# A change to a kernel

A Trainium2 kernel in raw Bass. Each change is traced through the code before it is run; then its result is given, and at the end why.

## The inputs

From the reference program:

~~~python
kernel_name = 'mk_gnn_ffn_d2_gnn_r32_84ba40'
~~~

The reference program's inputs, by name, type and shape:

~~~text
x: float32 [3125, 256]
src: int32 [50000]
dst: int32 [50000]
edge_attr_3: float32 [50000, 3]
edge_weight: float32 [50000]
L0_gnn_weight: float32 [256, 256]
L0_gnn_learnable_diag: float32 [256]
L0_gnn_bias: float32 [256]
L0_ffn_gate_w: float32 [256, 16]
L0_ffn_gate_b: float32 [16]
L0_ffn_w1: float32 [16, 256, 512]
L0_ffn_b1: float32 [16, 512]
L0_ffn_w2: float32 [16, 512, 256]
L0_ffn_b2: float32 [16, 256]
L0_ffn_gamma: float32 [256]
L0_ffn_beta: float32 [256]
L1_gnn_W: float32 [256, 256]
L1_gnn_a_src: float32 [8, 32]
L1_gnn_a_dst: float32 [8, 32]
L1_gnn_edge_W: float32 [256, 3]
L1_gnn_edge_b: float32 [256]
L1_gnn_bias: float32 [256]
L1_ffn_W1: float32 [256, 1024]
L1_ffn_b1: float32 [1024]
L1_ffn_Wg: float32 [1024, 8]
L1_ffn_bg: float32 [8]
L1_ffn_Wd: float32 [8, 1024, 256]
L1_ffn_bd: float32 [8, 256]
~~~

## The kernel

This version passes the check below. Parts that the changes do not touch are left out, as marked.

~~~python
import concourse.bass as bass
from concourse import mybir
from concourse.alu_op_type import AluOpType as ALU
from contextlib import ExitStack, contextmanager
F32 = mybir.dt.float32
I32 = mybir.dt.int32
BF16 = mybir.dt.bfloat16
ACT = mybir.ActivationFunctionType
AX = mybir.AxisListType.X
P = 128
N = 3125
C = 256
KC = C // P
# ... lines 14 to 16 left out
EP, EJ = 125, 400
EW = EP // 16 * 16
G = 4
GE = G * P
NG = (E + NT * (GE - 1)) // GE
UE, GU, UQ = 2 * P, 2, G // 2
NU = (E + NT * (UE - 1)) // UE
NUG = (NU + GU - 1) // GU
assert NU == NUG * GU
H, D = 8, 32
# ... lines 27 to 34 left out
BG = 4
NB = (NUG + BG - 1) // BG
BC, BU = BG * G, BG * GU
# ... lines 38 to 40 left out
class Chain:
    def __init__(self, eng, sem):
        self.eng, self.sem, self.base, self.n = eng, sem, 0, 0
# ... lines 44 to 47 left out
    def turn(self, i, per):
# ... lines 49 to 54 left out
class Pool_:
# ... lines 56 to 61 left out
    def sem(self, name):
        sem = self.nc.alloc_semaphore(f"{self.tag}_{name}")
        self.ctx.callback(spent.append, sem)
        return sem
# ... lines 66 to 70 left out
def bc(ap, at, n):
    shape = list(ap.shape)
    ap = ap.unsqueeze(at)
    return ap.broadcast_to(shape[:at] + [n] + shape[at:])
# ... lines 75 to 112 left out
def window_columns(link, V, cst, w, size, window, wide):
# ... lines 114 to 122 left out
    link(V.tensor_scalar(wide[:, 0, :], cst["ones"][:], at[:, 0:1], None, ALU.mult))
    return V.tensor_scalar(wide[:, 1, :], cst["ones"][:], start[:, 0:1], None, ALU.mult)
# ... lines 125 to 128 left out
def plan_edges(nc, a, A, cst, ek, rec1, tab1, mtab, mask, seen, buckets, starts, gbs, ewz, x, s_x, mean, scale, unsorted, dump):
    K = NT
    count, before = a.sb("count", [P, 2, K]), a.sb("before", [P, K])
    src, dst, nxt = (a.sb(m, [P, EJ], I32) for m in ("src", "dst", "nxt"))
# ... lines 133 to 136 left out
    wide = [a.sb(f"wide{k}", [P, 2, P]) for k in range(3)]
# ... lines 138 to 146 left out
    s_edge, s_over, s_act, s_std, s_wide, s_row, s_seen = (
        a.sem(m) for m in ("edge", "over", "act", "std", "wide", "row", "seen"))
    s_wn, s_bias, s_turned, s_enc, s_zero, s_split, s_out = (
        a.sem(m) for m in ("wn", "bias", "turned", "enc", "zero", "split", "out"))
    s_src, s_dst, s_in, s_next, s_falls, s_fell, s_clear, s_keys, s_of, s_pos, s_none = (
        a.sem(m) for m in ("src", "dst", "in", "next", "falls", "fell", "clear", "keys", "of", "pos", "none"))
    full = (NT - 1) * P
    with nc.Block() as block:
        @block.scalar
        def _(act):
# ... lines 157 to 160 left out
            act.wait_ge(s_src, 16)
            nc.scalar.copy(rec1[:EP, :, 0], src[:EP]).then_inc(s_of, 1)
# ... lines 163 to 184 left out
            nc.scalar.activation(scale[:], square[:], ACT.Sqrt, bias=eps[:, 0:1], scale=1.0 / C).then_inc(s_std, 1)
# ... lines 186 to 204 left out
        def _(dve):
            link, V = Chain(dve, s_chain), nc.vector
            of = [ek[k][:EP] for k in range(2)]
            dve.wait_ge(s_src, 16)
            link(V.tensor_scalar(part[:EP], src[:EP], 7, None, ALU.arith_shift_right))
# ... lines 210 to 248 left out
            window_columns(link, V, cst, w, GE, cst["ip"][:, 0:1], wide[0]).then_inc(s_wide, 1)
            dve.wait_ge(s_sums, 2)
            dve.wait_ge(s_wide, 1)
            window_ends(link, V, total_ps[1], w, UE)
            window_columns(link, V, cst, w, UE, cst["ip"][:, 0:1], wide[1]).then_inc(s_wide, 1)
            dve.wait_ge(s_wide, 2)
            window_columns(link, V, cst, w, UE, later[:, 0:1], wide[2]).then_inc(s_wide, 1)
# ... lines 256 to 262 left out
            link(V.reciprocal(scale[:], scale[:]))
        @block.tensor
        def _(pe):
# ... lines 266 to 282 left out
            for k, (to, at, rows) in enumerate(((0, 0, NG), (1, 0, P), (1, P, NU - P))):
                pe.wait_ge(s_wide, k + 1)
                for m in range(2):
                    last = nc.tensor.transpose(row_ps[to][:, m * 2 * P + at:m * 2 * P + at + rows], wide[k][0:rows, m, :],
# ... lines 287 to 289 left out
        def _(sp):
            last = (EP - 1) * EJ
            sp.dma_start(src[:EP], A["src"].rearrange("(p j) -> p j", p=EP)).then_inc(s_src, 16)
# ... lines 293 to 322 left out
def order_edges(nc, a, cst, rec, table, mask, seen, unsorted):
# ... lines 324 to 327 left out
    before, count, total, base = (a.sb(m, [P, NT]) for m in ("before", "count", "total", "base"))
# ... lines 329 to 334 left out
    with nc.Block() as block:
        @block.vector
        def _(dve):
            with guarded(dve, only_if):
                link, V = Chain(dve, s_chain), nc.vector
                for d, (shift, K) in enumerate(digits):
# ... lines 341 to 347 left out
                    link(V.tensor_tensor(m, bc(digit[:EP], 1, K), bc(cst["iota"][:EP, 0:K], 2, EJ), ALU.is_equal))
# ... lines 349 to 361 left out
                    link(V.tensor_tensor(s, s, bc(base[:EP, 0:K], 2, EJ), ALU.add))
# ... lines 363 to 404 left out
def message_rows(nc, a, A, cst, n, tab1, starts, buckets, gbs, dump, mtab, etab, segtab, ix1, penn, wts, s_w1, s_wts,
                 x, mean, scale, agg):
    H8 = H
# ... lines 408 to 418 left out
    fields, left = [a.sb(f"fields{s}", [P, BC, PF], BF16) for s in range(2)], a.sb("left", [P, BC, 3])
    rcb = [a.sb(f"rcb{s}", [P, BC, 32], BF16) for s in range(2)]
    prep = a.sb("prep", [P, BC, H8], BF16)
# ... lines 422 to 427 left out
    p_cnt, p_line = p_end[:, P:P + BC], p_end[:, 2 * P:2 * P + P // 2].bitcast(BF16)
    (s_chain, s_ix, s_hot, s_turned, s_hott, s_eth, s_mm, s_rw, s_id, s_go, s_fields, s_rcb, s_rct, s_place, s_prep,
     s_line, s_seg, s_back, s_isend, s_cnt, s_penn, s_clear, s_lines) = (a.sem(m) for m in (
         "chain", "ix", "hot", "turned", "hott", "eth", "mm", "rw", "id", "go", "fields", "rcb", "rct", "place", "prep",
         "line", "seg", "back", "isend", "cnt", "penn", "clear", "lines"))
    s_shift, s_n, s_agg, s_here, s_sum, s_took, s_bias, s_blank = (
        a.sem(m) for m in ("shift", "n", "agg", "here", "sum", "took", "bias", "blank"))
# ... lines 435 to 450 left out
    with nc.Block() as block:
        @block.sync
        def _(sp):
# ... lines 454 to 488 left out
            store_seg(NB - 1)
# ... lines 490 to 496 left out
            for k in range(2):
                sp.wait_ge(s_segst[k], 16 * ((NB - k + 1) // 2))
        @block.vector
        def _(dve):
            link, V = Chain(dve, s_chain), nc.vector
            def records(t):
# ... lines 503 to 508 left out
                V.tensor_tensor(of_unit, of_unit, bc(nbucket[:, gs[0] * GU:(gs[-1] + 1) * GU], 2, UQ),
# ... lines 510 to 533 left out
            def hots(g):
# ... lines 535 to 537 left out
                V.tensor_tensor(et[g % ES][:, 0:G * P].rearrange("p (q d) -> p q d", q=G), bc(cst["iota"][:], 1, G),
                                bc(rows[:, g % SR, :, 1], 2, P), ALU.is_equal).then_inc(s_hot, 1)
            def messages(g):
# ... lines 541 to 543 left out
                V.tensor_tensor(rw[g % RS][:, :, 0:C], p_m[g % 2][:], bc(rows[:, g % SR, :, 6], 2, C), ALU.mult).then_inc(s_rw, 1)
# ... lines 545 to 553 left out
            def counts(t):
                w = len(groups(t)) * G
                dve.wait_ge(s_cnt, t + 1)
                V.tensor_scalar(penn[:, t * BC:t * BC + w], p_cnt[:, 0:w], -1.0, BIG, ALU.add, ALU.mult).then_inc(s_penn, 1)
            def own_rows():
                V.tensor_tensor(shift[:], mean[:], scale[:], ALU.mult).then_inc(s_shift, 1)
                for i in range(OWN):
                    V.tensor_scalar(n[:, i, :], x[:, i, :], mean[:, i:i + 1], scale[:, i:i + 1], ALU.add, ALU.mult).then_inc(s_n, 1)
            def homes(g):
# ... lines 563 to 566 left out
                V.tensor_tensor(hott[g % 2][:], bc(cst["iota"][:], 1, G), bc(low[:, g % 2], 2, P),
# ... lines 568 to 608 left out
        def _(pe):
            T = nc.tensor
            def turn(g):
# ... lines 612 to 665 left out
            for g in range(AHEAD):
                turn(g)
            pe.wait_ge(s_n, NT)
            for g in range(NUG):
                t = g // BG
                products(g)
                if g + AHEAD < NUG:
                    turn(g + AHEAD)
# ... lines 674 to 682 left out
        def _(act):
# ... lines 684 to 692 left out
            def replicate(t):
# ... lines 694 to 699 left out
                S.copy(prep[:, 0:w, :], bc(flat(t)[:, :, 1], 2, H8)).then_inc(s_prep, 1)
# ... lines 701 to 703 left out
                S.copy(rcb[t % 2][:, 0:w, 0:3 * PF].rearrange("p c (i f) -> p c i f", f=PF),
                       bc(fields[t % 2][:, 0:w, :], 2, 3)).then_inc(s_rcb, 1)
# ... lines 706 to 726 left out
            for i in range(OWN, NT):
                S.activation(n[:, i, :], x[:, i, :], ACT.Identity, bias=shift[:, i:i + 1],
                             scale=scale[:, i:i + 1]).then_inc(s_n, 1)
# ... lines 730 to 743 left out
        def _(pool):
# ... lines 745 to 749 left out
            for g in range(NUG):
# ... lines 751 to 753 left out
                pool.sem_inc(s_go, 1)
# ... lines 755 to 761 left out
HW = H * (D + 1)
HR = C + H
HN = C + H
HP = C + 2 * H
# ... lines 766 to 779 left out
class Norm:
# ... lines 781 to 803 left out
    def scale(self, dve, link, V, c):
# ... lines 805 to 809 left out
def nodes0(nc, a, cst, wts, s_wts, x, n, agg, ntab, logits):
    two = range(2)
    xs, xt = [a.sb(f"xs{s}", [P, C]) for s in two], [a.sb(f"xt{s}", [P, C]) for s in two]
    nn, xg = [a.sb(f"nn{s}", [P, TB, C]) for s in two], [a.sb(f"xg{s}", [P, C]) for s in two]
    p_t, p_o, p_g = ([a.ps(f"{m}{s}", [P, 512]) for s in two] for m in ("p_t", "p_o", "p_g"))
# ... lines 815 to 818 left out
    s_store = [a.sem(f"store{s}") for s in two]
    AHEAD, BEHIND = 2, 8
    with nc.Block() as block:
        @block.sync
        def _(sp):
# ... lines 824 to 827 left out
            for k in two:
                sp.wait_ge(s_store[k], 16 * ((TURNS - k + 1) // 2))
        @block.vector
        def _(dve):
# ... lines 832 to 842 left out
            def normalized(c):
                norm.scale(dve, link, V, c)
# ... lines 845 to 849 left out
            def take(c):
                dve.wait_ge(s_l, (c + 1) * TB)
                V.tensor_tensor(logits[:, c * TB:(c + 1) * TB, :], p_l[:, 0:TB * E0].rearrange("p (t e) -> p t e", e=E0),
                                bc(wts["bg"][:], 1, TB), ALU.add).then_inc(s_took, 1)
# ... lines 854 to 870 left out
        def _(pe):
            T = nc.tensor
            def turn(i):
# ... lines 874 to 906 left out
            turn(0)
            for i in range(NT + BEHIND):
                if i + 1 < NT:
                    turn(i + 1)
# ... lines 911 to 939 left out
def gate(nc, tag, cst, logits, K, keys, weights):
    ranks = len(weights)
    with ExitStack() as ctx:
# ... lines 943 to 946 left out
        with nc.Block() as block:
            @block.vector
            def _(dve):
                link, V = Chain(dve, s_chain), nc.vector
                link(V.tensor_scalar(rev[:], cst["iota"][:, 0:K], -1.0, float(K), ALU.mult, ALU.add))
                for r in range(ranks):
                    key = keys[:, r * NT:(r + 1) * NT]
                    link(V.tensor_reduce(top[r][:], logits[:], AX, ALU.max))
                    link(V.tensor_tensor(eq[:], logits[:], bc(top[r][:], 2, K), ALU.is_equal))
                    link(V.tensor_tensor(eq[:], eq[:], bc(rev[:], 1, NT), ALU.mult))
                    link(V.tensor_reduce(key, eq[:], AX, ALU.max))
                    link(V.tensor_scalar(key, key, -1.0, float(K), ALU.mult, ALU.add))
                    if r < ranks - 1:
                        link(V.tensor_tensor(eq[:], bc(cst["iota"][:, 0:K], 1, NT), bc(key, 2, K), ALU.is_equal))
# ... lines 961 to 967 left out
                else:
                    V.tensor_tensor(logits[:], logits[:], bc(top[0][:], 2, K), ALU.subtract).then_inc(s_arg, 1)
# ... lines 970 to 973 left out
            def _(act):
                act.wait_ge(s_arg, 1)
                to = top[1] if ranks == 2 else logits
                nc.scalar.activation(to[:], to[:], ACT.Exp).then_inc(s_exp, 1)
def route(nc, a, cst, keys, ranks, K, S, experts, gather_at, scatter_at, first_load=None):
# ... lines 979 to 982 left out
    before, count, groups, ends, base = (a.sb(m, [P, K]) for m in ("before", "count", "groups", "ends", "base"))
# ... lines 984 to 993 left out
    with nc.Block() as block:
# ... lines 995 to 1005 left out
        def _(dve):
            link, V = Chain(dve, s_chain), nc.vector
            link(V.tensor_tensor(mask[:], bc(keys[:], 1, K), bc(cst["iota"][:, 0:K], 2, J), ALU.is_equal))
# ... lines 1009 to 1022 left out
            link(V.tensor_tensor(seen, seen, bc(base[:], 2, J), ALU.add))
# ... lines 1024 to 1031 left out
            for i in range(PARTS):
# ... lines 1033 to 1035 left out
                link(V.tensor_tensor(to[:, :, 0, :], bc(cst["iota"][:, 0:S], 1, JP), bc(slot[:, js], 2, S), ALU.is_equal))
                link(V.tensor_tensor(to[:, :, 1, :], to[:, :, 0, :], bc(column[:, js], 2, S), ALU.mult))
                link(V.tensor_scalar(to[:, :, 2, :], to[:, :, 0, :], cst["ip"][:, 0:1], None, ALU.mult))
                V.tensor_tensor(hot[i % 2][:], bc(cst["iota"][:], 1, JP), bc(lane[:, js], 2, P), ALU.is_equal).then_inc(s_hot, 1)
            link(V.tensor_tensor(cmp, bc(cst["iota"][0:1, 0:S], 2, K), bc(ends[0:1], 1, S), ALU.is_ge))
# ... lines 1041 to 1063 left out
def run_experts(nc, a, cst, tiles, count, experts, gather_at, scatter_at, rows_table, w1, b1t, FC, w2, b2, func, ytable,
                ready, extra):
    RS = 3
    two, slots = range(2), range(RS)
    HB = (FC * P + 511) // 512
    rows, ys = [a.sb(f"rows{s}", [P, C]) for s in slots], [a.sb(f"ys{s}", [P, C]) for s in slots]
    xt, ht = [a.sb(f"xt{s}", [P, C]) for s in two], [a.sb(f"ht{s}", [P, FC, P]) for s in two]
    turned, y = [a.ps(f"turned{s}", [P, 512]) for s in two], [a.ps(f"y{s}", [P, 512]) for s in two]
    hidden = [a.ps(f"hidden{s}", [P, HB * 512]) for s in two]
    s_turned, s_xt, s_hidden, s_ht, s_y, s_ys, s_go, s_own1, s_bias, s_own2 = (
        a.sem(m) for m in ("turned", "xt", "hidden", "ht", "y", "ys", "go", "own1", "bias", "own2"))
    s_rows, s_out = ([a.sem(f"{m}{s}") for s in slots] for m in ("rows", "out"))
    own1, own2 = a.sb("own1", [P, KC, FC * P]), a.sb("own2", [P, FC, C])
    bias = [a.sb(f"bias{s}", [P, FC]) for s in two]
    s_extra = a.sem("extra")
    with nc.Block() as block:
        @block.gpsimd
        def _(pool):
            def gather(t):
                if t >= RS:
                    pool.wait_ge(s_turned, t - RS + 1)
                    pool.sem_inc(s_go, 1)
# ... lines 1086 to 1088 left out
            def scatter(t):
                pool.wait_ge(s_ys, t + 1)
                pool.sem_inc(s_go, 1)
# ... lines 1092 to 1143 left out
        def _(pe):
            T = nc.tensor
            def turn(t):
# ... lines 1147 to 1172 left out
            turn(0)
            turn(1)
            first_products(0)
            for t in range(tiles):
                if t + 1 < tiles:
                    first_products(t + 1)
                if t + 2 < tiles:
                    turn(t + 2)
# ... lines 1181 to 1204 left out
def last_experts(nc, a, cst, tiles, experts, gather_at, scatter_at, table, w2, b2, out, s_w2, s_old):
    RS, YS = 6, 3
    two = range(2)
    half = FC1 // 2
    rows, ys = [a.sb(f"rows{s}", [P, HT]) for s in range(RS)], [a.sb(f"ys{s}", [P, C]) for s in range(YS)]
    ht, own2, part = [a.sb(f"ht{s}", [P, FC1, P]) for s in two], [a.sb(f"own2{s}", [P, FC1, C]) for s in two], a.sb("part", [P, C])
    turned, y = [a.ps(f"turned{s}", [P, FC1, P]) for s in two], [a.ps(f"y{s}", [P, 512]) for s in two]
    s_turned, s_ht, s_y, s_ys, s_go, s_own2, s_part = (a.sem(m) for m in ("turned", "ht", "y", "ys", "go", "own2", "part"))
    s_rows, s_out = ([a.sem(f"{m}{s}") for s in range(k)] for m, k in (("rows", RS), ("out", YS)))
    with nc.Block() as block:
        @block.gpsimd
        def _(pool):
            def gather(t):
                if t >= RS:
                    pool.wait_ge(s_ys, t - RS + 1)
                    pool.sem_inc(s_go, 1)
# ... lines 1221 to 1223 left out
            def scatter(t):
                pool.wait_ge(s_ys, t + 1)
                pool.sem_inc(s_go, 1)
# ... lines 1227 to 1273 left out
        def _(pe):
            T = nc.tensor
            def turn(t):
# ... lines 1277 to 1293 left out
            turn(0)
            for t in range(tiles):
                if t + 1 < tiles:
                    turn(t + 1)
                products(t)
        @block.scalar
        def _(act):
            S = nc.scalar
            def copy_rows(t):
                for k in two:
# ... lines 1304 to 1310 left out
def nodes1(nc, a, cst, A, wts, s_wts, x, n_table, ytable, wt, hparts, hdram, acc):
    two = range(2)
    got = [[a.sb(f"got{r}{c}", [P, TB, C])[:] for c in range(TURNS)] for r in two]
    got.append([acc[:, c * TB:(c + 1) * TB, 0:C] for c in range(TURNS)])
    n2 = [a.sb(f"n2{s}", [P, TB, C]) for s in two]
    w, av, minus = a.sb("w", [P, KC, HP]), a.sb("av", [P, 2, C]), a.sb("minus", [P, P], BF16)
    tmp, none = a.sb("tmp", [P, KC, C]), a.sb("none", [P, HR])
    xt = [a.sb(f"xt{s}", [P, C]) for s in two]
# ... lines 1319 to 1323 left out
    (s_av, s_chain, s_none, s_pw, s_w, s_wa, s_shift, s_n, s_t, s_xt, s_o, s_row, s_first, s_less, s_second, s_left,
     s_third, s_zero, s_clear, s_minus) = (a.sem(m) for m in (
         "av", "chain", "none", "pw", "w", "wa", "shift", "n", "t", "xt", "o", "row", "first", "less", "second", "left",
         "third", "zero", "clear", "minus"))
    s_got, s_out = [a.sem(f"got{c}") for c in range(TURNS)], [a.sem(f"out{s}") for s in range(4)]
    with nc.Block() as block:
        @block.sync
        def _(sp):
# ... lines 1332 to 1335 left out
            def store(i):
                sp.wait_ge(s_row, i + 1)
                sp.dma_start(hdram[i * P:(i + 1) * P], row[i % 4][:, H:HP]).then_inc(s_out[i % 4], 16)
# ... lines 1339 to 1350 left out
        def _(dve):
# ... lines 1352 to 1361 left out
            def update(c):
                norm.scale(dve, link, V, c)
# ... lines 1364 to 1370 left out
            def offsets(c):
                again.scale(dve, link, V, c)
# ... lines 1373 to 1376 left out
            V.tensor_scalar(minus[:], cst["ident"][:], -1.0, None, ALU.mult).then_inc(s_minus, 1)
            dve.wait_ge(s_av, 32)
            dve.wait_ge(s_w, 1)
            for k, to in ((0, w[:, :, H + C:HP]), (1, w[:, :, 0:H])):
                link(V.tensor_tensor(tmp[:], w[:, :, H:H + C], bc(av[:, k, :], 1, KC), ALU.mult))
                link(V.tensor_reduce(to, tmp[:].rearrange("p k (h d) -> p k h d", d=D), AX, ALU.add))
# ... lines 1383 to 1392 left out
        def _(pe):
            T = nc.tensor
            def turn(i):
# ... lines 1396 to 1410 left out
            def less_first(i):
# ... lines 1412 to 1415 left out
                T.matmul(p_less[i % 2][:, 0:HN], minus[:], hparts[:, i, 0, :], start=False, stop=True).then_inc(s_less, 1)
            def less_second(i):
# ... lines 1418 to 1421 left out
                T.matmul(p_left[0][:, 0:HN], minus[:], hparts[:, i, 0, :], start=False, stop=False)
                T.matmul(p_left[0][:, 0:HN], minus[:], hparts[:, i, 1, :], start=False, stop=True).then_inc(s_left, 1)
# ... lines 1424 to 1428 left out
            pe.wait_ge(s_minus, 1)
            turn(0)
            for i in range(NT + 2):
                if i % TB < TB - 1 and i + 1 < NT:
                    turn(i + 1)
# ... lines 1434 to 1439 left out
                if i % TB == TB - 1 and i + 1 < NT:
                    turn(i + 1)
        @block.scalar
        def _(act):
            S = nc.scalar
            def apply(i):
# ... lines 1446 to 1450 left out
                S.activation(n2[c % 2][:, b, :], x[:, i, :], ACT.Identity, bias=again.mean[:, i:i + 1],
                             scale=again.t0[:, i:i + 1]).then_inc(s_n, 1)
# ... lines 1453 to 1470 left out
            def clear(i):
                S.copy(acc[:, i, :], none[:]).then_inc(s_clear, 1)
            act.wait_ge(s_pw, 1)
            S.copy(w[:, :, H:H + C], p_w[:]).then_inc(s_w, 1)
# ... lines 1475 to 1535 left out
def hidden1(nc, a, cst, A, x, acc, front):
    w2, b2b, logits, s_w2, table = (front[m] for m in ("w2", "b2b", "logits", "s_w2", "table"))
    two = range(2)
    RS, half = 3, FC1 // 2
    w1, b1t = a.sb("w1", [P, KC, F1]), a.sb("b1t", [P, FC1])
    n, hr = [a.sb(f"n{s}", [P, CT, C]) for s in two], [a.sb(f"hr{s}", [P, CT, half * P]) for s in range(RS)]
    den, part = a.sb("den", [P, NT, H]), [a.sb(f"part{s}", [P, C]) for s in two]
    flat, wg, bg = a.sb("flat", [FC1, P]), a.sb("wg", [P, FC1, E1]), a.sb("bg", [P, E1])
    bi = a.sb("bi", [P, C])
    xt, ht = [a.sb(f"xt{s}", [P, KC, CT * P]) for s in two], [a.sb(f"ht{s}", [P, CT * P]) for s in two]
    flip = [a.sb(f"flip{s}", [E1, CT * P]) for s in two]
    p_t, p_h, p_r = ([a.ps(f"{m}{s}", [P, 512]) for s in two] for m in ("p_t", "p_h", "p_r"))
# ... lines 1548 to 1552 left out
    s_kept = [a.sem(f"kept{s}") for s in range(RS)]
    def tiles(c):
        return range(c * CT, min(c * CT + CT, NT))
    def wide(c):
        return len(tiles(c)) * P
    with nc.Block() as block:
        @block.sync
        def _(sp):
# ... lines 1561 to 1573 left out
            def store_units(m):
                lo, hi, at = tiles(m // 2)[0], tiles(m // 2)[-1] + 1, m % 2 * half * P
                sp.wait_ge(s_hr, (m + 1) * half)
                sp.dma_start(table[lo * P:hi * P, at:at + half * P].rearrange("(t p) f -> p t f", p=P),
                             hr[m % RS][:, 0:hi - lo, :]).then_inc(s_kept[m % RS], 16)
# ... lines 1579 to 1586 left out
            for k in range(RS):
                sp.wait_ge(s_kept[k], 16 * ((2 * CTURNS - k + RS - 1) // RS))
        @block.vector
        def _(dve):
            link, V = Chain(dve, s_chain), nc.vector
            sums = acc[:].rearrange("p t (h d) -> p t h d", d=D + 1)
            def node(i):
                to = part[i % 2]
                link(V.tensor_tensor(to[:].rearrange("p (h d) -> p h d", d=D), sums[:, i, :, 0:D],
                                     bc(den[:, i, :], 2, D), ALU.mult))
# ... lines 1597 to 1599 left out
            def normalized(c):
                norm.scale(dve, link, V, c)
# ... lines 1602 to 1605 left out
            def units_back(j):
                c, m, f = j // FC1, j // half, j % half
                dve.wait_ge(s_back, j + 1)
                if f == 0 and m >= RS:
                    dve.wait_ge(s_kept[m % RS], 16 * (m // RS))
                V.tensor_copy(hr[m % RS][:, 0:len(tiles(c)), f * P:(f + 1) * P],
                              p_r[j % 2][:, 0:wide(c)].rearrange("p (t m) -> p t m", m=P)).then_inc(s_hr, 1)
            link(V.tensor_scalar(den[:], sums[:, :, :, D], 1e-10, None, ALU.max))
            link(V.reciprocal(den[:], den[:]))
            dve.wait_ge(s_bi, 16)
            for c in two:
# ... lines 1617 to 1632 left out
            link(V.tensor_tensor(logits[:], p_l[:, 0:NT * E1].rearrange("p (t e) -> p t e", e=E1), bc(bg[:], 1, NT), ALU.add))
        @block.tensor
        def _(pe):
            T = nc.tensor
            def turn(i):
# ... lines 1638 to 1644 left out
            def hidden(j):
# ... lines 1646 to 1649 left out
                for k in range(KC):
                    last = T.matmul(p_h[j % 2][:, 0:wide(c)], w1[:, k, f * P:(f + 1) * P], xt[c % 2][:, k, 0:wide(c)],
# ... lines 1652 to 1661 left out
            def gates(j):
# ... lines 1663 to 1666 left out
                T.matmul(p_g[0:E1, 0:wide(c)], wg[:, f, :], ht[j % 2][:, 0:wide(c)], start=(f == 0),
# ... lines 1668 to 1676 left out
            for i in tiles(0):
                turn(i)
            for j in range(CTURNS * FC1):
                c, f = j // FC1, j % FC1
                hidden(j)
                if c + 1 < CTURNS and f >= 3 and f - 3 < len(tiles(c + 1)):
                    turn(tiles(c + 1)[f - 3])
# ... lines 1684 to 1687 left out
                    back(c - 1)
            turn_units(CTURNS * FC1 - 1)
            gates(CTURNS * FC1 - 1)
            back(CTURNS - 1)
        @block.scalar
        def _(act):
            S = nc.scalar
            def copy_turned(i):
                c, b = i // CT, i % CT
                act.wait_ge(s_t, i + 1)
                if c >= 2 and b == 0:
                    act.wait_ge(s_h, (c - 1) * FC1)
                S.copy(xt[c % 2][:, :, b * P:(b + 1) * P], p_t[i % 2][:, 0:C].rearrange("p (k m) -> p k m", k=KC)).then_inc(s_xt, 1)
            def units(j):
                c, f = j // FC1, j % FC1
                act.wait_ge(s_h, j + 1)
                if j >= 2:
                    act.wait_ge(s_back, j - 1)
                    act.wait_ge(s_g, j - 1)
                S.activation(ht[j % 2][:, 0:wide(c)], p_h[j % 2][:, 0:wide(c)], ACT.Gelu, bias=b1t[:, f:f + 1]).then_inc(s_ht, 1)
            def flips(c):
                act.wait_ge(s_g, (c + 1) * FC1)
                if c >= 2:
                    act.wait_ge(s_l, c - 1)
                S.copy(flip[c % 2][:, 0:wide(c)], p_g[0:E1, 0:wide(c)]).then_inc(s_flip, 1)
            act.wait_ge(s_b1, 1)
            S.copy(b1t[:], p_l[:, 0:FC1]).then_inc(s_bt, 1)
            act.wait_ge(s_bt, 1)
            norm.root(act, S, 0)
            norm.root(act, S, 1)
            for i in tiles(0):
                copy_turned(i)
            for j in range(CTURNS * FC1):
                c, f = j // FC1, j % FC1
                units(j)
                if c and f == 0:
                    flips(c - 1)
                if f == CT + 2 and c + 2 < CTURNS:
                    norm.root(act, S, c + 2)
                if c + 1 < CTURNS and f >= 3 and f - 3 < len(tiles(c + 1)):
                    copy_turned(tiles(c + 1)[f - 3])
            flips(CTURNS - 1)
def split(link, V, parts, rest, src):
    link(V.tensor_copy(parts[0], src))
    link(V.tensor_tensor(rest, src, parts[0], ALU.subtract))
    link(V.tensor_copy(parts[1], rest))
    link(V.tensor_tensor(rest, rest, parts[1], ALU.subtract))
    link(V.tensor_copy(parts[2], rest))
def attention(nc, a, cst, etab, segtab, ewz, ix1, penn, gb, keep, hparts, hdram, acc, spare):
    RS, SE, TS = 12, 10, 4
    two = range(2)
    LAG = 7
    BK = BU + 1
    ids, turns = a.sb("ids", [P, NB * BU + 1]), [a.sb(f"turns{s}", [P, H * BK + 1], BF16) for s in two]
    minus = a.sb("minus", [P, P])
    tops, ahead = (a.sb(m, [P, H, BK], BF16) for m in ("tops", "ahead"))
    hz = [a.sb(f"hz{s}", [P, ET], BF16) for s in range(SE)]
    seg = [a.sb(f"seg{s}", [P, 2, P], BF16) for s in two]
    hot = [a.sb(f"hot{s}", [P, G, P]) for s in two]
    rows = a.sb("rows", [P, RS, G, HR])
    enc = [a.sb(f"enc{s}", [P, G, C]) for s in two]
    al = [a.sb(f"al{s}", [P, BC, H]) for s in two]
    run, back = a.sb("run", [P, P]), a.sb("back", [P, P], BF16)
    ntop = [a.sb(f"ntop{s}", [P, H, BK], BF16) for s in two]
    fall = [a.sb(f"fall{s}", [P, H]) for s in two]
    total = [a.sb(f"total{s}", [P, HW])[:] for s in two] + [lent[:, 0:HW] for lent in spare]
    ex = [a.sb(f"ex{s}", [P, BC, H]) for s in two]
    msg = [a.sb(f"msg{s}", [P, G, HW]) for s in two]
    p_h = a.ps("p_h", [P, G, C])
    p_z = a.ps("p_z", [P, G, C])
# ... lines 1758 to 1768 stand in the diff
    def hot_of(g, q):
        return hz[g % SE][:, q * P:(q + 1) * P]
    def hott_of(g, q):
        return hz[g % SE][:, (G + q) * P:(G + q + 1) * P]
    with nc.Block() as block:
        @block.sync
        def _(sp):
            for g in range(NUG):
                t = g // BG
                if g % BG == 0:
                    w = len(groups(t)) * G * H
                    if t >= 2:
                        sp.wait_ge(s_rb, t - 1)
                    sp.dma_start(seg[t % 2][0:w], segtab[t, 0:w]).then_inc(s_seg[t % 2], 16)
                if g >= SE:
                    sp.wait_ge(s_wide, g - SE + 1)
                    sp.wait_ge(s_edge, (g - SE) // BG + 1)
                sp.dma_start(hz[g % SE][:], etab[g]).then_inc(s_hz[g % SE], 16)
        @block.gpsimd
        def _(pool):
            for g in range(NUG):
                if g >= RS:
                    pool.wait_ge(s_msg, g - RS + 1)
                for q in range(G):
                    nc.gpsimd.indirect_dma_start(
                        rows[:, g % RS, q, :], None, hdram,
                        bass.IndirectOffsetOnAxis(ap=ix1[:, g, q:q + 1], axis=0)).then_inc(s_rows[g % RS], 16)
        @block.tensor
        def _(pe):
            T = nc.tensor
            own = {}
            def own_tiles(g):
                own[g] = []
                for u in range(g * GU, (g + 1) * GU):
                    b = pe.value_load(gb[0:1, u:u + 1], min_val=0, max_val=NT - 1)
                    own[g].append(hparts[:, bass.ds(b, 1), :, :].rearrange("p a k c -> p (a k) c"))
            def encoders(g):
                pe.wait_ge(s_hz[g % SE], 16 * (g // SE + 1))
                if g:
                    pe.wait_ge(s_enc, g)
                for i in range(G // 2):
                    last = T.matmul(p_z[:, 2 * i:2 * i + 2, :], hz[g % SE][:, 2 * G * P:ET], ewz[:, 2 * i:2 * i + 2, :],
                                    start=True, stop=True)
                last.then_inc(s_z, 1)
            def destinations(g):
                if g:
                    pe.wait_ge(s_prod, g)
                for q in range(G):
                    for k in range(3):
                        last = T.matmul(p_h[:, q, :], hott_of(g, q), own[g][q // UQ][:, k, H:HN], start=(k == 0), stop=(k == 2))
                last.then_inc(s_h, 1)
# ... lines 1820 to 1825 stand in the diff
                        last = T.matmul(p_adst[:, c * H:(c + 1) * H], hott_of(g, q), own[g][q // UQ][:, k, 0:H],
                                        start=(g % BG == 0 and q == 0 and k == 0), stop=False)
                last.then_inc(s_adst, 1)
            def sources(t):
                gs = groups(t)
                w, at = len(gs) * G, slice(gs[0] % RS, gs[0] % RS + len(gs))
                for g in gs:
                    pe.wait_ge(s_rows[g % RS], 16 * G * (g // RS + 1))
                T.matmul(p_adst[:, 0:w * H].rearrange("p (c h) -> p c h", h=H), cst["ident"][:],
                         rows[:, at, :, C:HR].rearrange("p g q h -> p (g q) h"), start=False, stop=True).then_inc(s_src, 1)
            def line(t):
                w = len(groups(t)) * G * H
                pe.wait_ge(s_al, t + 1)
                if t:
                    pe.wait_ge(s_ex, t)
                T.transpose(p_line[0:w, 0:P], al[t % 2][:].rearrange("p c h -> p (c h)")[:, 0:w],
                            cst["ident"][:]).then_inc(s_line, 1)
            def turn_back(t):
                w = len(groups(t)) * G * H
                pe.wait_ge(s_rb, t + 1)
                T.transpose(p_back[:, 0:w], run[0:w, :], cst["ident"][0:w, 0:w]).then_inc(s_back, 1)
            def tops(t):
                pe.wait_ge(s_backc, t + 1)
                w = len(groups(t)) * G
                T.matmul(a_top[:, 0:w * H].rearrange("p (c h) -> p c h", h=H), cst["identb"][:],
                         bc(penn[:, t * BC:t * BC + w], 2, H), start=True, stop=False)
                for g in groups(t):
                    for q in range(G):
                        c = g % BG * G + q
                        last = T.matmul(a_top[:, c * H:(c + 1) * H], hot_of(g, q), back[:, c * H:(c + 1) * H],
                                        start=False, stop=(c + 1 == w))
                last.then_inc(s_top, 1)
            def edge_tops(t):
                w = len(groups(t)) * G * H
                pe.wait_ge(s_minus, 1)
                pe.wait_ge(s_new, t + 1)
                T.matmul(a_edge[:, 0:w], minus[:], al[t % 2][:].rearrange("p c h -> p (c h)")[:, 0:w], start=True, stop=False)
                for g in groups(t):
                    for q in range(G):
                        c = g % BG * G + q
                        last = T.matmul(a_edge[:, c * H:(c + 1) * H], hott_of(g, q), ntop[t % 2][:, :, g % BG * GU + q // UQ + 1],
                                        start=False, stop=((c + 1) * H == w))
                last.then_inc(s_edge, 1)
            def sums(g):
                pe.wait_ge(s_msg, g + 1)
                pe.wait_ge(s_wide, g + 1)
                pe.wait_ge(s_weight, g + 1)
                for u in range(g * GU, (g + 1) * GU):
                    if u >= 2:
                        pe.wait_ge(s_add, u - 1)
                    for r in range(UQ):
                        q = u % GU * UQ + r
                        last = T.matmul(p_acc[u % 2][:, 0:HW], hot[g % 2][:, q, :], msg[g % 2][:, q, :],
                                        start=(r == 0), stop=(r == UQ - 1))
                    last.then_inc(s_acc, 1)
            own_tiles(0)
            encoders(0)
            destinations(0)
            for s in range(NUG + LAG + 3):
                t, j = s // BG, s % BG
                if j == 0 and 0 < t <= NB:
                    line(t - 1)
                if j == 1 and 0 < t <= NB:
                    tops(t - 1)
                if s < NUG:
                    offsets(s)
                    if j == BG - 1 or s == NUG - 1:
                        sources(t)
                if s + 1 < NUG:
                    own_tiles(s + 1)
                    encoders(s + 1)
                    destinations(s + 1)
                if j == 0 and 0 < t <= NB:
                    turn_back(t - 1)
                if j == 1 and 0 < t <= NB:
                    edge_tops(t - 1)
                if 0 <= s - LAG - 1 < NUG:
                    sums(s - LAG - 1)
        @block.scalar
        def _(act):
            S = nc.scalar
            def encodings(g):
                act.wait_ge(s_z, g + 1)
                if g >= 2:
                    act.wait_ge(s_red, g - 1)
                S.activation(enc[g % 2][:], p_z[:], ACT.Relu).then_inc(s_enc, 1)
# ... lines 1912 to 1918 stand in the diff
                       ex[t % 2][:, j * G:(j + 1) * G, :].unsqueeze(3)).then_inc(s_weight, 1)
            def widen(g):
                act.wait_ge(s_hz[g % SE], 16 * (g // SE + 1))
                if g >= 2:
                    act.wait_ge(s_acc, (g - 1) * GU)
                S.copy(hot[g % 2][:], hz[g % SE][:, 0:G * P].rearrange("p (q d) -> p q d", q=G)).then_inc(s_wide, 1)
            def copy_back(t):
                w = len(groups(t)) * G * H
                act.wait_ge(s_back, t + 1)
                S.copy(back[:, 0:w], p_back[:, 0:w]).then_inc(s_backc, 1)
            def penalties(t):
                if t >= 2:
                    act.wait_ge(s_new, t - 1)
                S.copy(turns[t % 2][:, 0:H * BK].rearrange("p (h k) -> p h k", k=BK)[:, :, 1:BK],
                       bc(ids[:, t * BU:(t + 1) * BU], 1, H)).then_inc(s_turn, 1)
            def falls(t):
                act.wait_ge(s_new, t + 1)
                S.activation(fall[t % 2][:], fall[t % 2][:], ACT.Exp).then_inc(s_fall, 1)
            def keep_totals(g):
                for u in range(g * GU, (g + 1) * GU):
                    b = act.value_load(gb[0:1, u:u + 1], min_val=0, max_val=NT - 1)
                    act.wait_ge(s_add, u + 1)
                    if u:
                        act.wait_ge(s_kept, u)
                    S.copy(acc[:, bass.ds(b, 1), :].rearrange("p a c -> p (a c)"), total[u % TS][:]).then_inc(s_kept, 1)
# ... lines 1944 to 1950 stand in the diff
            for s in range(NUG + LAG + 3):
                t, j = s // BG, s % BG
                if 0 <= s - LAG - 3 < NUG:
                    keep_totals(s - LAG - 3)
                if s + 1 < NUG:
                    encodings(s + 1)
                if j == 0 and 0 < t <= NB:
                    penalties(t - 1)
                    copy_back(t - 1)
                if j == 1 and 0 < t <= NB:
                    falls(t - 1)
                if j == 2 and 0 < t <= NB:
                    exponents(t - 1)
                if 0 <= s - LAG < NUG:
                    weights(s - LAG)
                if 0 < s - LAG < NUG:
                    widen(s - LAG)
            act.wait_ge(s_kept, NU)
        @block.vector
        def _(dve):
            link, V = Chain(dve, s_chain), nc.vector
            def same_windows():
                link(V.memset(ids[:], 1.0))
                link(V.tensor_copy(ids[:, 1:NU + 1], keep[:]))
                link(V.tensor_tensor(keep[:], ids[:, 1:NU + 1], ids[:, 0:NU], ALU.is_equal))
                link(V.memset(ids[:, NU:NB * BU + 1], -2.0 * BIG))
                for s in two:
                    link(V.memset(turns[s][:], -2.0 * BIG))
                V.tensor_scalar(ids[:, 0:NU], keep[:], -1.0, 2.0 * BIG, ALU.add, ALU.mult).then_inc(s_pen, 1)
            def products(g):
                t, j, e = g // BG, g % BG, enc[g % 2]
                dve.wait_ge(s_h, g + 1)
                dve.wait_ge(s_enc, g + 1)
                V.tensor_tensor(e[:], e[:], p_h[:], ALU.mult).then_inc(s_prod, 1)
                dve.wait_ge(s_prod, g + 1)
                V.tensor_reduce(al[t % 2][:, j * G:(j + 1) * G, :].rearrange("p q h -> p (q h)"),
                                e[:].rearrange("p q (h d) -> p (q h) d", h=H), AX, ALU.add).then_inc(s_red, 1)
            def alphas(t):
                gs = groups(t)
                w = len(gs) * G
                to = al[t % 2][:, 0:w]
                dve.wait_ge(s_red, gs[-1] + 1)
                dve.wait_ge(s_src, t + 1)
                link(V.tensor_tensor(to, to, p_adst[:, 0:w * H].rearrange("p (c h) -> p c h", h=H), ALU.add))
                V.scalar_tensor_tensor(to, to, 0.2, to, ALU.mult, ALU.max).then_inc(s_al, 1)
            def segments(t):
                w = len(groups(t)) * G * H
                dve.wait_ge(s_seg[t % 2], 16 * (t // 2 + 1))
                dve.wait_ge(s_line, t + 1)
                link(V.tensor_tensor_scan(run[0:w], seg[t % 2][0:w, 0, :], p_line[0:w, 0:P], 0.0, ALU.add, ALU.max))
                V.tensor_tensor(run[0:w], run[0:w], seg[t % 2][0:w, 1, :], ALU.mult).then_inc(s_rb, 1)
            def maxima(t):
                gs = groups(t)
                n, w = len(gs) * GU, len(gs) * G
                top = ntop[t % 2]
                dve.wait_ge(s_top, t + 1)
                link(V.tensor_reduce(tops[:, :, 1:n + 1].rearrange("p h u -> p u h"),
                                     a_top[:, 0:w * H].rearrange("p (u q h) -> p u h q", q=UQ, h=H), AX, ALU.max))
                dve.wait_ge(s_turn, t + 1)
                link(V.tensor_tensor_scan(ahead[:].rearrange("p h k -> p (h k)"), turns[t % 2][:, 0:H * BK],
                                          tops[:].rearrange("p h k -> p (h k)"), 0.0, ALU.add, ALU.max))
                link(V.tensor_tensor_scan(top[:].rearrange("p h k -> p (h k)")[:, ::-1], turns[t % 2][:, 1:H * BK + 1][:, ::-1],
                                          ahead[:].rearrange("p h k -> p (h k)")[:, ::-1], 0.0, ALU.add, ALU.max))
                link(V.scalar_tensor_tensor(fall[t % 2][:], tops[:, :, 0], turns[t % 2][:, 1:2], top[:, :, 1], ALU.add,
                                            ALU.subtract))
                V.tensor_copy(tops[:, :, 0], top[:, :, n]).then_inc(s_new, 1)
# ... lines 2017 to 2028 stand in the diff
                if u >= TS:
                    dve.wait_ge(s_kept, u - TS + 1)
                if j == 0:
                    dve.wait_ge(s_fall, t + 1)
                    link(V.tensor_tensor(to[:].rearrange("p (h d) -> p h d", d=D + 1),
                                         last[:].rearrange("p (h d) -> p h d", d=D + 1), bc(fall[t % 2][:], 2, D + 1), ALU.mult))
                    dve.wait_ge(s_acc, u + 1)
                    V.tensor_tensor(to[:], to[:], p_acc[u % 2][:, 0:HW], ALU.add).then_inc(s_add, 1)
                else:
                    dve.wait_ge(s_acc, u + 1)
                    V.scalar_tensor_tensor(to[:], last[:], keep[:, u:u + 1], p_acc[u % 2][:, 0:HW], ALU.mult,
                                           ALU.add).then_inc(s_add, 1)
                dve.wait_ge(s_add, u + 1)
            V.tensor_scalar(minus[:], cst["ident"][:], -1.0, None, ALU.mult).then_inc(s_minus, 1)
            same_windows()
            link(V.memset(tops[:], -BIG))
            link(V.memset(total[TS - 1][:], 0.0))
            for s in range(NUG + LAG + 3):
                t, j = s // BG, s % BG
                if s < NUG:
                    products(s)
                if j == 0 and 0 < t <= NB:
                    segments(t - 1)
                if j == 1 and 0 < t <= NB:
                    maxima(t - 1)
                if 0 <= s - LAG - 2 < NUG:
                    for u in range((s - LAG - 2) * GU, (s - LAG - 1) * GU):
                        gathered(u)
                if 0 <= s - LAG < NUG:
                    messages(s - LAG)
                if s < NUG and (j == BG - 1 or s == NUG - 1):
                    alphas(t)
def build(nc, A, out):
    spent.clear()
    with ExitStack() as ctx:
        top = Pool_(nc, ctx, "top")
        cst = {n: top.sb(n, [P, P]) for n in ("iota", "lower", "ident", "ones")}
        cst["identb"], cst["ip"] = top.sb("identb", [P, P], BF16), top.sb("ip", [P, 1])
        with ExitStack() as c1:
            constants(nc, Pool_(nc, c1, "const"), cst)
        gb = [top.sb(f"gb{k}", [33, of], I32) for k, of in enumerate((NG, NU))]
        ix1, penn = top.sb("ix1", [P, NUG, G], I32), top.sb("penn", [P, NUG * G], BF16)
        ewz = top.sb("ewz", [P, G, C], BF16)
        s_x = top.sem("x_in")
        tab1 = nc.dram_tensor("tab1", (E + GE, 8), F32, kind="Internal").ap()
        mtab = nc.dram_tensor("mtab", (DUMP + 3 * BG * GE, RW), F32, kind="Internal").ap()
        ntab = nc.dram_tensor("ntab", (NPAD, C), F32, kind="Internal").ap()
        hdram = nc.dram_tensor("hdram", (NPAD + P, HR), F32, kind="Internal").ap()
        etab = nc.dram_tensor("etab", (NUG, P, ET), BF16, kind="Internal").ap()
        segtab = nc.dram_tensor("segtab", (NB, P, 2, P), BF16, kind="Internal").ap()
        x = top.sb("x", [P, NT, C])
        with ExitStack() as cx:
            b = Pool_(nc, cx, "plan")
            starts = [places[32:33, :] for places in gb]
            buckets = [b.sb(f"bucket{k}", [P, of]) for k, of in enumerate((NG, NU))]
            dump = b.sb("dump", [P, 3 * BG, G])
            mean, scale = b.sb("mean", [P, NT]), b.sb("scale", [P, NT])
            with ExitStack() as c2:
                a = Pool_(nc, c2, "edges")
                ek = [a.sb(f"key{k}", [P, EJ]) for k in range(2)]
                rec1, unsorted = a.sb("rec1", [P, EJ, 8]), a.sb("unsorted", [1, 1], I32)
                mask, seen = a.sb("mask", [P, NT, EJ]), a.sb("seen", [P, NT, EJ])
                with ExitStack() as c3:
                    plan_edges(nc, Pool_(nc, c3, "place"), A, cst, ek, rec1, tab1, mtab, mask, seen, buckets, starts, gb, ewz, x, s_x, mean, scale,
                               unsorted, dump)
                with ExitStack() as c3:
                    order_edges(nc, Pool_(nc, c3, "order"), cst, rec1, tab1, mask, seen, unsorted)
            w = Pool_(nc, cx, "wts")
            wts = {m: w.sb(m, shape) for m, shape in (
                ("b1t", [P, E0, FC0]), ("gabe", [P, 2, C]), ("wn", [P, KC, C]))}
# ... lines 2099 to 2101 left out
            with ExitStack() as ce:
                wts["w1"] = Pool_(nc, ce, "first").sb("w1", [P, E0, KC, F0])
                with ExitStack() as cn:
# ... lines 2105 to 2109 left out
                    with ExitStack() as c2:
                        agg = Pool_(nc, c2, "agg").sb("agg", [P, NT, C])
                        with ExitStack() as c3:
                            message_rows(nc, Pool_(nc, c3, "msgs"), A, cst, n, tab1, starts, buckets, gb, dump, mtab,
                                         etab, segtab, ix1, penn, wts, s_w1, s_wts, x, mean, scale, agg)
# ... lines 2115 to 2118 left out
            acc = Pool_(nc, cx, "sum").sb("acc", [P, NT, HW])
            with ExitStack() as c0:
                hparts = Pool_(nc, c0, "heads").sb("parts", [P, NT, 3, HN], BF16)
                with ExitStack() as c1:
                    nodes1(nc, Pool_(nc, c1, "upd1"), cst, A, wts, s_wts, x, ntab, ytab, wt, hparts, hdram, acc)
                with ExitStack() as c1:
                    attention(nc, Pool_(nc, c1, "att"), cst, etab, segtab, ewz, ix1, penn, gb[1], buckets[1], hparts, hdram, acc,
# ... lines 2126 to 2131 left out
            with ExitStack() as c0:
                hidden1(nc, Pool_(nc, c0, "hid1"), cst, A, x, acc, front)
            ffn1(nc, cst, out, front)
_INS = ['x', 'src', 'dst', 'edge_attr_3', 'edge_weight', 'L0_gnn_weight', 'L0_gnn_learnable_diag', 'L0_gnn_bias',
# ... lines 2136 to 2153 left out
~~~

## The check

Each version is built for the chip and then run in the instruction-level simulator with its race detector on. The run must end, and the outputs must be finite and agree with the reference within bounds. A version can fail by a data race, a semaphore race, a deadlock, NaN or inf, wrong values, a read of memory that it has not written, or a refusal by the build. The simulator fills memory that was never written with NaN and refuses most reads of bytes that still belong to an earlier tile. The race detector takes semaphore waits and drains, with what follows from them, as order. Queue order serves between TensorE's matmuls and transposes, except in the row-tile case below; on another engine it does not order a compute instruction's write after an earlier compute instruction's read, whatever the distance. It also counts as data races, when nothing orders them, two engines on one PSUM bank and 32-partition quadrant, reads included; two matmuls from different row tiles of one tiling mode into one bank and quadrant; and two Pool instructions in which different Q7 cores both read or both write the same 16 partitions, the cores being counted from each operand's start partition. A wait on an engine's compute instruction covers its earlier compute instructions. Most reads of SBUF or PSUM bytes last written under another tensor's name are refused, padding included.

## Change 1, to the kernel above

~~~diff
--- before.py
+++ after.py
@@ -1758,11 +1758,12 @@
     p_acc = [a.ps(f"p_acc{s}", [P, 512]) for s in two]
     p_adst = a.ps("p_adst", [P, 512])
     p_top = a.ps("p_top", [P, 512])
+    p_ex = [p_adst[:, (s + 1) * BC * H:(s + 2) * BC * H].rearrange("p (c h) -> p c h", h=H) for s in two]
     p_line, p_back, a_top, a_edge = (p_top[:, k * P:(k + 1) * P] for k in range(4))
     (s_z, s_enc, s_h, s_prod, s_red, s_adst, s_al, s_line, s_chain, s_rb, s_back, s_backc, s_top, s_new, s_fall, s_edge,
-     s_src, s_minus, s_pen, s_turn, s_ex, s_msg, s_wide, s_acc, s_add, s_go, s_weight, s_kept) = (a.sem(m) for m in (
+     s_src, s_minus, s_pen, s_turn, s_ex, s_exc, s_msg, s_wide, s_acc, s_add, s_go, s_weight, s_kept) = (a.sem(m) for m in (
          "z", "enc", "h", "prod", "red", "adst", "al", "line", "chain", "rb", "back", "backc", "top", "new", "fall", "edge",
-         "src", "minus", "pen", "turn", "ex", "msg", "wide", "acc", "add", "go", "weight", "kept"))
+         "src", "minus", "pen", "turn", "ex", "exc", "msg", "wide", "acc", "add", "go", "weight", "kept"))
     s_rows, s_hz, s_seg = ([a.sem(f"{m}{s}") for s in range(k)] for m, k in (("rows", RS), ("hz", SE), ("seg", 2)))
     def groups(t):
         return range(t * BG, min(t * BG + BG, NUG))
@@ -1820,6 +1821,10 @@
             def offsets(g):
                 if g >= BG:
                     pe.wait_ge(s_al, g // BG)
+                if g == LAG:
+                    pe.wait_ge(s_ex, 1)
+                if g > LAG:
+                    pe.wait_ge(s_msg, g - LAG)
                 for q in range(G):
                     c = g % BG * G + q
                     for k in range(3):
@@ -1912,7 +1917,7 @@
             def weights(g):
                 t, j = g // BG, g % BG
                 if j == 0:
-                    act.wait_ge(s_ex, t + 1)
+                    act.wait_ge(s_exc, t + 1)
                 if g >= 2:
                     act.wait_ge(s_acc, (g - 1) * GU)
                 S.copy(msg[g % 2][:].rearrange("p q (h d) -> p q h d", d=D + 1)[:, :, :, D:D + 1],
@@ -1944,7 +1949,9 @@
             def exponents(t):
                 w = len(groups(t)) * G
                 act.wait_ge(s_edge, t + 1)
-                S.activation(ex[t % 2][:, 0:w], a_edge[:, 0:w * H].rearrange("p (c h) -> p c h", h=H), ACT.Exp, scale=-1.0).then_inc(s_ex, 1)
+                act.wait_ge(s_adst, min((t + 1) * BG + 3, NUG))
+                S.activation(p_ex[t % 2][:, 0:w], a_edge[:, 0:w * H].rearrange("p (c h) -> p c h", h=H), ACT.Exp, scale=-1.0).then_inc(s_ex, 1)
+                S.activation(ex[t % 2][:, 0:w], a_edge[:, 0:w * H].rearrange("p (c h) -> p c h", h=H), ACT.Exp, scale=-1.0).then_inc(s_exc, 1)
             act.wait_ge(s_pen, 1)
             encodings(0)
             widen(0)
@@ -2017,12 +2024,14 @@
                 dve.wait_ge(s_new, t + 1)
             def messages(g):
                 t, j = g // BG, g % BG
-                dve.wait_ge(s_ex, t + 1)
+                dve.wait_ge(s_ex, min((g + LAG - 2) // BG, NB))
+                dve.wait_ge(s_adst, min(g + LAG + 1, NUG))
+                dve.wait_ge(s_src, (g + LAG + 1) // BG if g + LAG + 1 < NUG else NB)
                 if g >= 2:
                     dve.wait_ge(s_acc, (g - 1) * GU)
                 V.tensor_tensor(msg[g % 2][:].rearrange("p q (h d) -> p q h d", d=D + 1)[:, :, :, 0:D],
                                 rows[:, g % RS, :, 0:C].rearrange("p q (h d) -> p q h d", d=D),
-                                bc(ex[t % 2][:, j * G:(j + 1) * G, :], 3, D), ALU.mult).then_inc(s_msg, 1)
+                                bc(p_ex[t % 2][:, j * G:(j + 1) * G, :], 3, D), ALU.mult).then_inc(s_msg, 1)
             def gathered(u):
                 t, j = u // BU, u % BU
                 last, to = total[(u - 1) % TS], total[u % TS]
~~~

### Trace

1. The hunks, in order.
 - Hunk 1: adds views `p_ex[0]`, `p_ex[1]` on `p_adst`, columns 128:256 and 256:384 (BC*H = 16*8 = 128), and a semaphore `s_exc`.
 - Hunk 2: `offsets(g)` on TensorE gains `wait_ge(s_ex, 1)` at g == 7 and `wait_ge(s_msg, g - LAG)` for g > 7.
 - Hunk 3: `weights` on ScalarE waits on `s_exc` in place of `s_ex`.
 - Hunk 4: `exponents` waits on `s_adst`, writes exp to `p_ex` with `s_ex`, then repeats it into SBUF `ex` with `s_exc`. Both read `a_edge`, a quarter of `p_top`.
 - Hunk 5: `messages` on VectorE waits on `s_ex`, `s_adst` and `s_src` with new counts, and reads `p_ex`.

2. Shapes and legality. `p_adst` is [P, 512] fp32, one 2 KiB bank; columns 0:128 hold attention terms, and 128:384 lie inside it. ScalarE writes fp32 to PSUM, which is allowed. `messages` takes `rows` from SBUF and `p_ex` from PSUM, so there is one PSUM tensor input. No PSUM tile is added. `start=True` in `offsets` clears bits over the bank but not the data, as the Trainium skill's PSUM page states, so `p_ex` values survive. This closes.

3. Bank `p_adst`: can TensorE's `offsets` meet `exponents` or `messages`? Step s issues `offsets(s)` on TensorE and `messages(s-7)` on VectorE; `exponents(t-1)` is at s = 4t+2. First trips: `exponents(0)` at s=6 waits `s_adst >= min(7, NUG)`, so offsets 0..6 are finished. `offsets(7)` waits `s_ex >= 1`. `messages(0)` waits `s_ex >= 5//4 = 1`, `s_adst >= 8`, `s_src >= 8//4 = 2`, so `offsets(7)` and `sources(1)` are finished. `offsets(8)` waits `s_msg >= 1` and `s_al >= 2`. The alternation holds.

4. Middle trip, s=10. `exponents(1)` waits `s_adst >= 11`; `offsets(10)` had waited `s_msg >= 3`, so messages 0..2 precede the write. `messages(3)` waits `s_ex >= 8//4 = 2`, and `offsets(11)` waits `s_msg >= 4`, hence also follows that write. `alphas(2)` waits `s_src >= 3`, after `offsets(11)`. While offsets still run, this bank is ordered.

5. Deadlock? `messages(0)` needs `offsets(7)`, which needs `exponents(0)`, which needs `edge_tops(0)` from TensorE step 5 and offsets up to 6. `messages(2)` at s=9 needs `s_acc >= 2` from `sums(0)` at TensorE step 8, and `offsets(9)`, which needs `s_msg >= 2`. The pool's first reuse, g=12, needs `s_msg >= 1`. No cycle appears.

6. Bank `p_top`: who relied on the old meaning of `s_ex`? `p_line, p_back, a_top, a_edge` are four column ranges of the one bank. `line(t)` holds `if t: pe.wait_ge(s_ex, t)` before `T.transpose(p_line[0:w, 0:P], ...)`. Before the change `s_ex` came from the only ScalarE read of `a_edge`, so that wait kept TensorE off the bank until the read was done. Now `s_ex` comes from the first activation, and the second, with `.then_inc(s_exc, 1)`, reads `a_edge` after it. The question is whether another wait puts that second read before `line`.

7. Later trips first. `line(2)` opens TensorE step 12. At step 11 `sums(3)` waits `s_weight >= 4`; `weights(3)` is issued on ScalarE at step 10, after both activations of `exponents(1)`. A wait on an engine's compute instruction covers its earlier compute instructions, so `line(2)` follows. In general `sums(4t-5)` covers `line(t)` for t >= 2.

8. `line(1)` opens TensorE step 8. `sums(s - LAG - 1)` at step 7 would be `sums(-1)` and is not issued; `sums(0)` comes at the end of step 8, after `line(1)`. The latest TensorE waits on ScalarE and VectorE up to there:
 - `encoders(8)` at step 7 waits `s_enc >= 8`, from `encodings(7)`, issued on ScalarE in step 6 before `exponents(0)`. This does not cover it.
 - `destinations(8)` waits `s_prod >= 8`, from `products(7)`, which itself waits `s_enc >= 8`. The same bound.
 - `offsets(7)` waits `s_ex >= 1`, the first activation only.
 - `line(1)` waits `s_al >= 2`. `alphas(1)` follows `messages(0)` on VectorE at step 7; those waits are `s_ex >= 1`, `s_adst`, `s_src` and `s_red`. VectorE's earlier ScalarE waits are `s_turn` and `s_enc`, both signalled before `exponents(0)`.
 - `s_exc` is awaited only in `weights`, on ScalarE itself.
 So nothing orders the second activation of `exponents(0)` with `line(1)`.

9. Footprint. The transpose writes `p_line[0:128, 0:P]`, all four quadrants, w = 4*4*8 = 128. The activation reads `a_edge` on 128 partitions, 128 columns of the same bank. The columns are disjoint, but the Trainium skill's PSUM page makes bank and quadrant the unit and counts reads. Elapsed time favours the activation finishing first, since `messages(0)` and `alphas(1)` stand between, but no semaphore states it and the detector goes by ordering.

10. Tail of the `p_adst` scheme. From EP*EJ = 50000 edges and NT = 25, NU = 220 and NUG = 110, so NB = 28 (E itself is in a line left out). `exponents(27)` at s=114 waits `s_adst >= min(115, 110)` and `s_edge >= 28`; no `offsets` remains to carry `s_msg`. `edge_tops(27)` at step 113 follows `maxima(27)`, which precedes `messages(106)` on VectorE, and `sums(104)` gives only `s_msg >= 105`. `messages(106)` reads `p_ex[0]` while `exponents(27)` writes `p_ex[1]`, one bank, unordered. This is a second bank conflict, much later.

11. Other places. `weights` reads SBUF `ex` after `s_exc >= t + 1`, which is right. Parity of `p_ex[t % 2]` matches writer and reader: `messages(3)`, the last reader of slot 0 for t=0, precedes `exponents(2)` at s=14 through `offsets(11)`. Values are the same exponentials, so no numerical fault arises.

12. Weighing: the first fault met is at step 8, TensorE's `line(1)` against ScalarE's second `a_edge` read, released by an `s_ex` that no longer covers the last reader. It is unordered on every schedule. The tail conflict is the same kind. The forecast is a data race by PSUM bank conflict.

Verdict before the run: it fails with a data race (chance of passing: 4 in 100).

### Result

The version failed with a data race.

~~~text
PsumBankConflict: PSUM bank conflict (core 0): PE WRITE(att_p_top) and the earlier Activation READ(att_p_top) both use PSUM bank 7, partitions 0-31, and nothing orders them: the earlier instruction is Activation instruction #1119 and engine PE is only synchronized with Activation instructions through #1118.
Prior Instruction I-45927 : ACT Activation out=[dt.float32@att_ex0_set:[[128, 128], [1, 128]]] in=[dt.float32@att_p_top_set+384:[[512, 128], [1, 128]], 0, -1, 0] func=ActivationFunctionType.Exp  update:S[att_exc]++1
Current Instruction I-31393 :  PE Matmult wait:S[att_ex]>=1 out=[dt.float32@att_p_top_set:[[512, 128], [1, 128]]] in=[dt.float32@top_ident_set:[[128, 128], [1, 128]], dt.float32@att_al1_set:[[128, 128], [1, 128]]] start_tensor_calc=True stop_tensor_calc=True is_transpose=True tile_size=(128, 128) tile_position=(0, 0)  update:S[att_line]++1
~~~

## Trying a fix

Step 8 found it: Activation #1119 is the second activation of `exponents(0)`, incrementing `att_exc`; PE's `line(1)` waits only `att_ex>=1`, covering #1118. Both use bank 7. `line` needs `s_exc`. Step 10's tail conflict also needs curing, as do `exponents(26)` against `messages(102)` and `alphas(27)`.

~~~diff
--- before.py
+++ after.py
@@ -1843,5 +1843,5 @@
                 pe.wait_ge(s_al, t + 1)
                 if t:
-                    pe.wait_ge(s_ex, t)
+                    pe.wait_ge(s_exc, t)
                 T.transpose(p_line[0:w, 0:P], al[t % 2][:].rearrange("p c h -> p (c h)")[:, 0:w],
                             cst["ident"][:]).then_inc(s_line, 1)
@@ -1951,4 +1951,7 @@
                 act.wait_ge(s_edge, t + 1)
                 act.wait_ge(s_adst, min((t + 1) * BG + 3, NUG))
+                act.wait_ge(s_al, t + 1 if (t + 1) * BG + 3 < NUG else NB)
+                if t:
+                    act.wait_ge(s_msg, t * BG - 1)
                 S.activation(p_ex[t % 2][:, 0:w], a_edge[:, 0:w * H].rearrange("p (c h) -> p c h", h=H), ACT.Exp, scale=-1.0).then_inc(s_ex, 1)
                 S.activation(ex[t % 2][:, 0:w], a_edge[:, 0:w * H].rearrange("p (c h) -> p c h", h=H), ACT.Exp, scale=-1.0).then_inc(s_exc, 1)
~~~

`line(t)` now follows both activations of `exponents(t - 1)`. At the tail, `exponents(26)` waits for 28 `s_al` and 103 `s_msg`, and `exponents(27)` for 107 `s_msg`; all come from VectorE steps before the waiting ScalarE step, so no cycle appears. Earlier counts were already implied. The remaining risk is a hidden fault in the PSUM copy or a left-out value of E, which sets the tail. Chance of passing: 87 in 100.

The patched version passed the check.

The run confirms the patched order in the check; on a chip it was not run. The patch cures the fault: `line` waits for the last reader. Neither hunk was tested alone, so the tail waits are not proven needed, and their step numbers rest on left-out lines for E and NT. Up to `exponents(25)` they repeat existing order; at the tail they give up the overlap of `exponents` with `alphas(27)` and `messages`. The printed lines show no further place to mend.

## Why change 1 failed

Two engines may not touch one PSUM bank and 32-partition quadrant unordered, reads included and whatever the columns: the check's statement and the Trainium skill's PSUM page both say so. Before change 1 the wait on `s_ex` sufficed, because `s_ex` came from the only `a_edge` read.

The same rule governs the tail of `p_adst`. In earlier trips the order between ScalarE and VectorE passes through a later `offsets`, which waits on `s_al` and `s_msg`. After `offsets(109)` none is left to carry it, so the patch lets `exponents` wait on VectorE itself.

On a chip a real overlap raises `PSUM_COLLISION`, and the colliding read mostly gets wrong data, by that page. Whether it would occur is not run: `messages(0)` and `alphas(1)` come between on VectorE, so overlap is less likely, though no semaphore excludes it.

The trace in hindsight. The forecast was right. Step 8 decided it, by showing that no TensorE wait before `line(1)` reaches the second activation; step 7 rightly limits the gap to t = 1, since `sums(3)` waits for `weights(3)` before `line(2)`.

Step 10 rests on left-out lines for E and NT. No run reported its tail pair, `messages(106)` with `exponents(27)`; the patched version orders it, as `s_msg` must reach 27*4-1 = 107. The trace overlooked `exponents(26)`, which in the failing version is likewise unordered with `messages(102)` and `alphas(27)`. The new wait for 28 `s_al` orders both, since `messages(102)` precedes `alphas(27)` on VectorE; the wait for 103 `s_msg` repeats part of that. The reported pair, columns 0 to 127 against 384 to 511 of one bank, bears out step 9 on disjoint columns.

To carry over. When one instruction that releases a PSUM bank is split into two with separate semaphores, check every wait on the old semaphore: a wait by another engine that guarded the bank must cover the last access, unless another wait already orders it, as `sums(3)` does for `line(2)`. Where order passes through a later loop trip, check the last trips, which have no later one.
